# Modulated graph transformer layer: label attention, self-attention and MLP

A Trainium2 kernel in raw Bass, and a series of changes to it. Each change is traced through the code, then its result is given.

The kernel runs a transformer layer over 64 graphs of 64 nodes with 256 features, taken as 16 groups of four graphs (NG = 16) or 32 half-group tiles (NT = 32). Three phases follow each other and overlap at their seams: `gat` attends from nodes to the first 20 nodes of their graph, `att` is self-attention within a graph, and `mlp` is the gated feed-forward part. Each engine has its own written program: sync issues the DMAs, the tensor engine fills the eight banks of `PS`, the vector and scalar engines read and evacuate them, and Pool works on SBUF only. Buffers such as `q1`, `k1`, `Kd1`, `Vd1`, `h` and `gt` are doubled by `g % 2`, and many products are summed from high and low halves. All order between engines comes from semaphores, and most wait values count groups, tiles or DMA increments.

## The inputs

The reference program's inputs, by name, type and shape:

~~~text
x: float32 [64, 64, 256]
cond_1024: float32 [64, 256]
mask_BxSxSx11_ik0: int32 [64, 64, 64, 11]
L0_cond_W_self: float32 [256, 512]
L0_cond_b_self: float32 [256]
L0_cond_w_bias: float32 [11]
L0_cond_b_bias: float32 []
L0_cond_Wq: float32 [2, 256, 256]
L0_cond_bq: float32 [2, 256]
L0_cond_Wk: float32 [2, 256, 256]
L0_cond_bk: float32 [2, 256]
L0_cond_Wout: float32 [2, 16, 16, 256]
L0_cond_bout: float32 [2, 256]
L1_cond_Wqkv: float32 [256, 768]
L1_cond_bqkv: float32 [768]
L1_cond_Wproj: float32 [256, 256]
L1_cond_bproj: float32 [256]
L1_cond_W1: float32 [256, 1024]
L1_cond_b1: float32 [1024]
L1_cond_W2: float32 [1024, 256]
L1_cond_b2: float32 [256]
L1_cond_Wt: float32 [256, 1536]
L1_cond_bt: float32 [1536]
L1_cond_g1: float32 [256]
L1_cond_be1: float32 [256]
L1_cond_g2: float32 [256]
L1_cond_be2: float32 [256]
~~~

## The kernel

This version passes the check below. Parts that the changes do not touch are left out, as marked.

~~~python
from contextlib import ExitStack
import numpy as np
import concourse.bass as bass
import concourse.mybir as mybir
F32 = mybir.dt.float32
F32R = mybir.dt.float32r
I32 = mybir.dt.int32
ALU = mybir.AluOpType
ACT = mybir.ActivationFunctionType
AX = mybir.AxisListType
NB = 64
N = 64
T = NB * N
M = 20
L = 11
GB = 4
GT = GB * N
NG = NB // GB
NT = 2 * NG
NEG = -9000000000000000.0
EPS = 1e-05
VEC = {}
# ... lines 23 to 27 left out
NV = _at
ROWS = ("bself", "bo0", "bo1", "btg1", "bproj", "btg2", "b2")
HP = 32
VE = 4 * 17
TERMS = ((0, 0), (0, 1), (1, 0))
def build(nc, xT, x, adj, condT, wSx_in, wSq_in, wL0, wT, wA, wM1, wM2, vecs, rows, ident_in, out):
    def dram(name, shape):
        t = nc.dram_tensor(name, shape, F32)
# ... lines 36 to 39 left out
    with ctx:
        def sem(name):
            return ctx.enter_context(nc.semaphore(name))
        def sems(name, n):
            return [sem(f"{name}{i}") for i in range(n)]
        PS = ctx.enter_context(nc.psum_tensor("PS", [128, 8, 512], F32))
        def sb(name, shape, dt=F32, on=ctx):
            return on.enter_context(nc.sbuf_tensor(name, shape, dt))
# ... lines 48 to 52 left out
        X = sb("X", [128, NT, 256])
# ... lines 54 to 128 left out
        TP = Xw[:, 1536:2048].rearrange("p (c b) -> p c b", c=8)
# ... lines 130 to 144 left out
        s_warm, s_setup, s_wql, s_bo, s_si, s_silu, s_tp, s_ab, s_gs, s_qs = (
            sem(n) for n in ("s_warm", "s_setup", "s_wql", "s_bo", "s_si", "s_silu", "s_tp", "s_ab", "s_gs", "s_qs"))
        s_nz, s_sf, s_l2, s_l3, s_l4, s_bias, s_sb, s_mx, s_kr, s_rec, s_o, s_x1 = (
            sem(n) for n in ("s_nz", "s_sf", "s_l2", "s_l3", "s_l4", "s_bias", "s_sb", "s_mx", "s_kr", "s_rec", "s_o",
                             "s_x1"))
        s_bs, s_ba, s_be, s_xn, s_k1, s_m1x, s_d1, s_rc1, s_o1, s_y, s_gh, s_gl, s_y2 = (
            sem(n) for n in ("s_bs", "s_ba", "s_be", "s_xn", "s_k1", "s_m1x", "s_d1", "s_rc1", "s_o1", "s_y", "s_gh",
                             "s_gl", "s_y2"))
        s_ce, s_q4, s_wqh, s_adf, s_sfT, s_v0, s_q0, s_p, s_pt, s_wah, s_w1h, s_w2h = (
            sem(n) for n in ("s_ce", "s_q4", "s_wqh", "s_adf", "s_sfT", "s_v0", "s_q0", "s_p", "s_pt", "s_wah", "s_w1h", "s_w2h"))
        s_v1d = sem("s_v1d")
        d_t2 = sem("d_t2")
        s_hf, s_q1, s_v1, s_e1, s_pt1, s_ot, s_g = (
            sem(n) for n in ("s_hf", "s_q1", "s_v1", "s_e1", "s_pt1", "s_ot", "s_g"))
        s_half, s_sfh, s_sfl, s_zk, s_zv, s_vo, s_zk1, s_zv1, s_vo1, s_l1, s_sub, s_oa, s_us, s_u, s_wal, s_w1l, s_w2l = (
            sem(n) for n in ("s_half", "s_sfh", "s_sfl", "s_zk", "s_zv", "s_vo", "s_zk1", "s_zv1", "s_vo1", "s_l1", "s_sub", "s_oa", "s_us",
                             "s_u", "s_wal", "s_w1l", "s_w2l"))
        s_pw, s_hh, s_hl, s_xb, s_x2, s_oh, s_ol, s_xb2, s_x3 = (
            sem(n) for n in ("s_pw", "s_hh", "s_hl", "s_xb", "s_x2", "s_oh", "s_ol", "s_xb2", "s_x3"))
        def v(name, c=0, w=1):
            a = VEC[name][0] + c
# ... lines 166 to 184 left out
        def _(e):
            def load_x(g):
                e.dma_start(xs[g % 3][:, :, :], xTv[:, :, g * GT:(g + 1) * GT]).then_inc(d_x[g % 3], 16)
            def load_adj(g):
                e.dma_start(ad[:, :, :], adjv[:, 2 * g:2 * g + 2, :]).then_inc(d_ad, 16)
            def load_query(g):
                q4 = qb_mem[g * GB:(g + 1) * GB, :].rearrange("(i b) f -> b i f", b=2)
                for b in range(2):
                    e.dma_start(qbt[64 * b:64 * b + 64, :, :], q4[b].unsqueeze(0).to_broadcast([64, 2, 256])
                                ).then_inc(d_qb, 16)
            def load_gate(g, b):
                q4 = gate_mem[g * GB:(g + 1) * GB, 0:512].rearrange("(i b) f -> b i f", b=2)
                e.dma_start(gt[g % 2][64 * b:64 * b + 64, :, :], q4[b].unsqueeze(0).to_broadcast([64, 2, 512])
                            ).then_inc(d_gt[g % 2], 16)
            def load_gate_mlp(g):
                q4 = gate_mem[g * GB:(g + 1) * GB, 512:1024].rearrange("(i b) f -> b i f", b=2)
                for b in range(2):
                    e.dma_start(gtm[g % 2][64 * b:64 * b + 64, :, :], q4[b].unsqueeze(0).to_broadcast([64, 2, 512])
                                ).then_inc(d_gtm[g % 2], 16)
            def store(g):
# ... lines 205 to 207 left out
            def gat(s):
                if 1 <= s < NG - 2:
                    e.wait_ge(s_self, 2 * s)
                    load_x(s + 2)
                if 2 <= s < NG - 1:
                    e.wait_ge(s_sf, 2 * s + 2)
                    load_query(s + 1)
                if 2 <= s <= NG + 1:
                    g = s - 2
                    if g == 2:
                        e.wait_ge(s_bo, 2)
                    if g == 3:
                        e.wait_ge(s_ab, 8)
                    e.dma_start(X[:, 2 * g:2 * g + 2, :], xv[:, 2 * g:2 * g + 2, :]).then_inc(d_xt[g % 2], 16)
                if 2 <= s < NG:
                    e.wait_ge(s_adf, s)
                    load_adj(s)
                if s % 2 and 3 <= s < 10:
                    k = s // 2 - 1
                    if k == 0:
                        e.wait_ge(s_wql, 1)
                    e.dma_start(wAs[:, :, k * 256:(k + 1) * 256], wA[:, :, k * 256:(k + 1) * 256]).then_inc(d_q[k], 16)
                if 1 <= s <= NG:
                    g = s - 1
                    e.wait_ge(s_kr, g // 2 + 1)
                    if g >= 2:
                        e.wait_ge(s_S, 2 * (g - 1))
                    if g < 2:
                        e.wait_ge(s_zk, 2)
                    for k in range(8):
                        e.dma_start(Kd0[g % 2][16 * k:16 * k + 16, :, :, 20 * (k % 4):20 * (k % 4) + 20].rearrange(
                            "p c b m -> p (c b) m"), Kr[16 * k:16 * k + 16, g % 2, :, :].rearrange(
                                "p c (b m) -> p (c b) m", m=M)).then_inc(d_kd0[g % 2], 16)
                if s == 1:
                    e.wait_ge(s_adf, 1)
                    load_adj(1)
                if s == 3:
                    e.wait_ge(s_gs, 2)
                    e.dma_start(gate_mem, gS).then_inc(d_gm, 16)
                if s == 5:
                    e.wait_ge(d_gm, 16)
            def scatter(g, part):
                if g == 0:
                    e.wait_ge(s_zk1, 2)
                if g >= 2:
                    e.wait_ge(s_S1, 2 * (g - 1))
                for k in range(4 * part, 4 * part + 4):
                    e.dma_start(Kd1[g % 2][16 * k:16 * k + 16, :, :, 64 * (k % 2):64 * (k % 2) + 64].rearrange(
                        "p c b k -> p (c b) k"), k1[g % 2][16 * k:16 * k + 16, :, :].rearrange(
                            "p c (b k) -> p (c b) k", k=N)).then_inc(d_kd1[g % 2], 16)
            def att(s):
                if 5 <= s <= NG + 2:
                    e.wait_ge(s_x2, s - 4)
                    load_gate(s - 3, 0)
                if s < NG:
                    e.wait_ge(s_k1, s + 1)
                if 3 <= s < 7:
                    k = s - 3
                    e.dma_start(wm1[:, :, k * 256:(k + 1) * 256], wM1[:, :, k * 256:(k + 1) * 256]).then_inc(d_m1[k], 16)
                if 8 <= s < 12:
                    k = s - 8
                    e.dma_start(wm2[:, 2 * k:2 * k + 2, :], wM2[:, 2 * k:2 * k + 2, :]).then_inc(d_m2[k], 16)
                if s == 12 or s == 14:
                    load_gate_mlp(s // 2 - 6)
                if s < NG:
                    scatter(s, 0)
                if 5 <= s <= NG + 2:
                    load_gate(s - 3, 1)
                if s < NG:
                    scatter(s, 1)
                if s == 2:
                    e.wait_ge(s_x1, NT)
                    for g in range(2):
                        load_gate(g, 0)
                        load_gate(g, 1)
            def mlp(s):
                if s <= NG:
                    e.wait_ge(s_x3, 2 * (s - 2))
                    load_gate_mlp(s - 1)
                store(s - 2)
            e.dma_start(cT, condT.rearrange("(c p) b -> p c b", p=128)).then_inc(d_c, 16)
# ... lines 289 to 293 left out
            load_x(1)
            e.dma_start(wG[:, :, 0:512], wL0[:, :, 512:1024]).then_inc(d_gk, 16)
            e.dma_start(wG[:, :, 512:1024], wL0[:, :, 1024:1536]).then_inc(d_gv, 16)
            e.dma_start(wqs, wL0[:, :, 0:512]).then_inc(d_gq, 16)
            load_adj(0)
            load_x(2)
            e.dma_start(wt[:, :, 0:768], wT[:, :, 0:768]).then_inc(d_t, 16)
            e.wait_ge(s_qs, 1)
            e.dma_start(qb_mem, qS).then_inc(d_qbm, 16)
            e.dma_start(wt[:, :, 768:1536], wT[:, :, 768:1536]).then_inc(d_t2, 16)
            e.dma_start(rowB, rows[3:7, :].rearrange("k f -> (k f)").unsqueeze(0).to_broadcast([64, 1024])
                        ).then_inc(d_rows, 16)
            e.dma_start(boB[:, :], rows[0, :].unsqueeze(0).to_broadcast([128, 256])).then_inc(d_rows, 16)
            e.dma_start(boT, rows[1:3, :].rearrange("k f -> (k f)").unsqueeze(0).to_broadcast([128, 512])
                        ).then_inc(d_rows, 16)
            e.wait_ge(d_qbm, 16)
            load_query(2)
            for s in range(NG + 2):
                gat(s)
            e.wait_ge(s_k1, 1)
            scatter(0, 0)
            scatter(0, 1)
            for s in range(1, NG + 3):
                att(s)
            for g in range(2):
                e.wait_ge(s_x3, 2 * g + 2)
                load_gate_mlp(g + 2)
                store(g)
            store(2)
            for s in range(5, NG + 2):
                mlp(s)
            e.wait_ge(d_out, 16 * NT)
        @block.tensor
        def _(e):
# ... lines 328 to 398 left out
            def queries(g, d):
                if g == 0:
                    e.wait_ge(s_wql, 1)
                e.wait_ge(s_sfl, g + 1)
                if d and g % 2 == 0:
# ... lines 404 to 433 left out
            def weights_turned(g, i):
                e.wait_ge(s_p, 2 * g + i + 1)
                if i:
                    e.wait_ge(s_pt, 4 * g + 2)
                elif g:
                    e.wait_ge(s_o, 2 * g)
                p = t0[i][:, :, :, :].rearrange("p k h m -> p (k h m)")
                for r in range(2):
                    for c in range(4):
                        k = 4 * r + c
                        a = turn(PS[:, 6 + r, c * 128:(c + 1) * 128], p[:, k * 128:(k + 1) * 128])
                    a.then_inc(s_T, 1)
            def outputs(g, i):
                e.wait_ge(s_pt, 2 * (2 * g + i + 1))
                e.wait_ge(s_v0, g + 1)
                if g == 0:
                    e.wait_ge(s_vo, 4)
                if i == 0:
                    e.wait_ge(s_sb, 2 * g + 2)
                elif g == NG - 1:
                    e.wait_ge(s_k1, 2)
                    e.wait_ge(s_v1, 1)
                for r in range(2):
                    for c in range(4):
                        for b in range(2):
                            a = e.matmul(PS[64 * b:64 * b + 64, outputs_bank(g, i, r), c * VE:(c + 1) * VE],
                                         PT0[i][:, r, c * 128 + 64 * b:c * 128 + 64 * b + 64],
                                         Vd0[g % 2][:, 2 * i + b, 4 * r + c, :], start=True, stop=True)
                a.then_inc(s_O, 1)
            def modulation():
                e.wait_ge(d_t, 16)
                e.wait_ge(s_silu, 1)
                e.wait_ge(s_q4, 4)
                for k, m in enumerate((0, 1, 2, 3, 6, 7, 8, 9)):
                    if m == 6:
                        e.wait_ge(d_t2, 16)
                    for j in range(2):
                        a = e.matmul(PS[:, 4, k * 64:(k + 1) * 64], wt[:, j, m * 128:(m + 1) * 128], cE[:, j, :],
                                     start=j == 0, stop=j == 1)
                a.then_inc(s_mod, 1)
                for k, m in enumerate((2, 5)):
                    for j in range(2):
                        a = e.matmul(PS[0:64, 5, k * 256:(k + 1) * 256], cE[:, j, :], wt[:, j, m * 256:(m + 1) * 256],
                                     start=j == 0, stop=j == 1)
                a.then_inc(s_gatem, 1)
            def gat(s):
# ... lines 480 to 514 left out
                if s == 1:
                    modulation()
            def turn_norm(n):
                e.wait_ge(s_xn, 2 * n + 2)
                if n:
                    e.wait_ge(s_hf, n)
                    if n == NG + 2:
                        e.wait_ge(s_y, NG - 2)
                else:
                    e.wait_ge(s_v0, NG - 1)
                for i in range(2):
                    for c in range(2):
                        a = turn(PS[:, 3, c * GT + i * 128:c * GT + (i + 1) * 128], xn[n % 2][:, i, c * 128:(c + 1) * 128])
                a.then_inc(s_th, 1)
            def scores1(g, i):
                if i == 0:
                    e.wait_ge(s_q1, g + 1)
                    e.wait_ge(d_kd1[g % 2], 128 * (g // 2 + 1))
                    if g:
                        e.wait_ge(s_pt1, 2 * g)
                    else:
                        e.wait_ge(s_o, NT - 1)
                        e.wait_ge(s_pt, 4 * NG)
                else:
                    e.wait_ge(s_d1, 2 * g + 1)
                for c in range(2):
                    for b in range(2):
                        for r in range(4):
                            a = e.matmul(PS[64 * b:64 * b + 64, 4 + r, c * 128:(c + 1) * 128],
                                         q1[g % 2][32 * r:32 * r + 32, c, (2 * i + b) * N:(2 * i + b + 1) * N],
                                         Kd1[g % 2][32 * r:32 * r + 32, c, 2 * i + b, :], start=True, stop=True)
                a.then_inc(s_S1, 1)
            def keys1(g):
                e.wait_ge(s_hl, g + 1)
                if g == 0:
                    e.wait_ge(s_wal, 4)
                    e.wait_ge(s_q0, 2 * NG - 1)
                elif g >= 5:
                    e.wait_ge(s_y, g - 4)
                else:
                    e.wait_ge(s_k1, g)
                    if g == 2:
                        e.wait_ge(s_o, NT)
                for c in range(2):
                    a = product(PS[:, 0, c * GT:(c + 1) * GT],
                                lambda p, j: wAr[:, p, j, 256 + c * 128:256 + (c + 1) * 128],
                                lambda p, j: h[g % 2][:, p, j, :], 2)
                a.then_inc(s_K1, 1)
            def queries1(g):
                e.wait_ge(s_hl, g + 1)
                if g >= 3:
                    e.wait_ge(s_ot, g - 2)
                elif g:
                    e.wait_ge(s_q1, g)
                else:
                    e.wait_ge(s_q0, 2 * NG)
                for c in range(2):
                    a = product(PS[:, 1, c * GT:(c + 1) * GT], lambda p, j: wAr[:, p, j, c * 128:(c + 1) * 128],
                                lambda p, j: h[g % 2][:, p, j, :], 2)
                a.then_inc(s_Q1, 1)
            def values1(g):
                if g == 0:
                    e.wait_ge(s_v0, NG)
                elif g >= 2:
                    e.wait_ge(s_o1, 2 * (g - 1))
                else:
                    e.wait_ge(s_v1, 1)
                    e.wait_ge(s_o, NT)
                for i in range(2):
                    a = product(PS[:, 2, i * 256:(i + 1) * 256], lambda p, j: h[g % 2][:, p, j, i * 128:(i + 1) * 128],
                                lambda q, j: wAr[:, q, j, 768:1024], 2)
                a.then_inc(s_V1, 1)
            def weights_turned1(g, i):
                t = 2 * g + i
                e.wait_ge(s_e1, t + 1)
                if i == 0:
                    e.wait_ge(s_d1, t + 2)
                p = E1[i][:, :, :].rearrange("p h k -> p (h k)")
                for k in range(8):
                    a = turn(PS[:, 4 + 2 * i + k // 4, k % 4 * 128:(k % 4 + 1) * 128], p[:, k * 128:(k + 1) * 128])
                a.then_inc(s_T1, 1)
            def outputs1(g, i):
                t = 2 * g + i
                e.wait_ge(s_pt1, t + 1)
                if i == 0 and g < NG - 1:
                    e.wait_ge(s_v1, g + 2)
                    e.wait_ge(s_v1d, g + 1)
                else:
                    e.wait_ge(s_o1, t)
                if t == NT - 2:
                    e.wait_ge(s_ot, NG - 1)
                for p in range(8):
                    for q in range(4):
                        a = e.matmul(PS[32 * q:32 * q + 32, 2, 34 * p:34 * p + 34], PT1[i][:, p, 32 * q:32 * q + 32],
                                     Vd1[g % 2][:, 2 * i + q // 2, p, :], start=True, stop=True)
                a.then_inc(s_O1, 1)
# ... lines 611 to 620 left out
            def projection(g):
                e.wait_ge(s_ol, g + 1)
                if g < NG - 4:
                    e.wait_ge(s_k1, g + 5)
                elif g == NG - 4:
                    e.wait_ge(s_hf, NG + 2)
# ... lines 627 to 632 left out
                for i in range(2):
                    for j in range(2):
                        for p, q in TERMS:
                            a = e.matmul(PS[:, projection_bank(g), i * 256:(i + 1) * 256], oT[:, q, j, i * 128:(i + 1) * 128],
                                         wAr[:, p, j, 512:768], start=j == 0 and p + q == 0, stop=j == 1 and p == 1)
                a.then_inc(s_pj, 1)
            def att(s):
                a = s - 2
                if s == 3:
                    outputs1(a - 1, 0)
                    scores1(a, 0)
                else:
                    scores1(a, 0)
                    outputs1(a - 1, 0)
                if s < NG:
                    keys1(s)
                else:
                    hidden(0, 0)
                turn_norm(s + 1)
                scores1(a, 1)
                outputs1(a - 1, 1)
                queries1(s - 1)
                if s > 3:
                    values1(s - 1)
                weights_turned1(a, 0)
                weights_turned1(a, 1)
                if s == 3:
                    values1(s - 1)
                if a >= 2:
                    projection(a - 2)
                turn_outputs(a - 1)
            def hidden(g, q):
# ... lines 665 to 669 left out
                if g:
                    if g == 1 and q < 2:
                        e.wait_ge(s_pt1, NT)
                    else:
                        e.wait_ge(s_g, 8 * (g - 1) + 2 * q + 2)
# ... lines 675 to 678 left out
                else:
                    e.wait_ge(s_pt1, NT - 1)
                for c in range(2):
                    m = 2 * q + c
# ... lines 683 to 700 left out
            def mlp(s):
                if s < NG:
                    turn_norm(NG + s)
                for k in range(2):
                    if 1 <= s <= NG:
                        hidden(s - 1, 2 * k)
                        hidden(s - 1, 2 * k + 1)
                    if s >= 2:
                        second(s - 2, k)
# ... lines 710 to 724 left out
            keys1(0)
            queries1(0)
            scores(NG - 1, 0)
            turn_norm(2)
            values1(0)
            outputs(NG - 2, 1)
            scores(NG - 1, 1)
            weights_turned(NG - 1, 0)
            keys1(1)
            outputs(NG - 1, 0)
            weights_turned(NG - 1, 1)
            turn_norm(3)
            scores1(0, 0)
            outputs(NG - 1, 1)
            queries1(1)
            scores1(0, 1)
            values1(1)
            keys1(2)
            weights_turned1(0, 0)
            weights_turned1(0, 1)
            for s in range(3, NG + 1):
                att(s)
            scores1(NG - 1, 0)
            outputs1(NG - 2, 0)
            hidden(0, 1)
            scores1(NG - 1, 1)
            outputs1(NG - 2, 1)
            projection(NG - 3)
            weights_turned1(NG - 1, 0)
# ... lines 754 to 786 left out
        def _(e):
# ... lines 788 to 800 left out
            def soften(g, i):
                t = 2 * g + i
                t3 = t0[i][:, :, :, 0:M]
                e.wait_ge(s_S, t + 1)
                e.wait_ge(s_bias, t + 1)
                e.tensor_tensor(t3, PS[:, 4:6, :].rearrange("p r (d x) -> p (r d) x", d=2)[:, :, 0:160].rearrange(
                    "p k (h m) -> p k h m", m=M), bias[g % 2][i][:, :, :].rearrange("p r (d m) -> p (r d) m", d=2)
                    .unsqueeze(2).to_broadcast([128, 4, 8, M]), ALU.add).then_inc(s_sb, 1)
                e.wait_ge(s_sb, t + 1)
                e.tensor_reduce(mx0[i][:, :], t3.rearrange("p k h m -> p (k h) m"), AX.X, ALU.max).then_inc(s_mx, 1)
# ... lines 811 to 818 left out
            def weigh_last():
                e.wait_ge(s_O, NT)
                for r in range(2):
                    acc = PS[:, 2 * r, 0:272].rearrange("p (h e) -> p h e", e=17)
                    a = e.reciprocal(rec0[1][:, r, :], acc[:, :, 16])
                a.then_inc(s_rec, 1)
                e.wait_ge(s_rec, NT)
                e.wait_ge(s_oa, NT - 2)
                for r in range(2):
                    acc = PS[:, 2 * r, 0:272].rearrange("p (h e) -> p h e", e=17)
                    a = e.tensor_tensor(o0[1][:, r, :, :].rearrange("p d (h e) -> p (d h) e", e=16), acc[:, :, 0:16],
                                    spread(rec0[1][:, r, :], 16), ALU.mult)
                a.then_inc(s_o, 1)
            def rectify(g, i):
                t = 2 * g + i
                e.wait_ge(s_u, t + 1)
                e.wait_ge(d_xt[g % 2], 16 * (g // 2 + 1))
                e.scalar_tensor_tensor(out=X[:, t, :], in0=u0[i][:, :], scalar=0.0, in1=X[:, t, :], op0=ALU.max,
                                       op1=ALU.add).then_inc(s_x1, 1)
            def keys(g):
                e.wait_ge(s_K, g // 2 + 1)
# ... lines 840 to 880 left out
            def scales(n):
                e.wait_ge(s_tp, 2)
                A, B, gn, be, sh = ((mA1, mB1, "g1", "be1", 0), (mA2, mB2, "g2", "be2", 4))[n]
                e.tensor_scalar(TP[:, sh + 2:sh + 4, :], TP[:, sh + 2:sh + 4, :], 1.0, None, ALU.add).then_inc(s_ab, 1)
                e.wait_ge(s_ab, 4 * n + 1)
                e.tensor_tensor(A[:, :, :], TP[:, sh + 2:sh + 4, :], spread(v(gn, 0, 2), 64), ALU.mult).then_inc(s_ab, 1)
                e.tensor_tensor(B[:, :, :], TP[:, sh + 2:sh + 4, :], spread(v(be, 0, 2), 64), ALU.mult).then_inc(s_ab, 1)
                e.wait_ge(s_ab, 4 * n + 3)
                e.tensor_tensor(B[:, :, :], B[:, :, :], TP[:, sh:sh + 2, :], ALU.add).then_inc(s_ab, 1)
            def output_biases():
                e.tensor_tensor(boB[:, :], boB[:, :], boT[:, 0:256], ALU.add).then_inc(s_bo, 1)
                e.wait_ge(s_bo, 1)
                e.tensor_tensor(boB[:, :], boB[:, :], boT[:, 256:512], ALU.add).then_inc(s_bo, 1)
            def prepare():
                e.wait_ge(d_vec, 16)
# ... lines 896 to 904 left out
            def gat(s):
# ... lines 906 to 911 left out
                if s == 1:
                    e.wait_ge(s_qbm, 1)
                    e.tensor_copy(qS, PS[0:64, 3, 0:256]).then_inc(s_qs, 1)
                    e.wait_ge(s_wqh, 1)
                    e.tensor_tensor(wqr[:, 1, :, :], wqs, wqr[:, 0, :, :], ALU.subtract).then_inc(s_wql, 1)
                    prepare()
                if 0 <= a < NG:
# ... lines 919 to 953 left out
            def statistics(n):
                g = n % NG
                for i in range(2):
                    if n < NG:
                        e.wait_ge(s_x1, 2 * g + i + 1)
                    else:
                        e.wait_ge(s_x2, g + 1)
                    e.bn_stats(st[i][:, :], X[:, 2 * g + i, :]).then_inc(s_bs, 1)
                for i in range(2):
                    e.wait_ge(s_bs, 2 * n + i + 1)
                    e.bn_aggr(mv[n % 2][:, i, :], st[i][:, :]).then_inc(s_ba, 1)
                e.wait_ge(s_ba, 2 * n + 2)
                e.tensor_scalar(mv[n % 2][:, :, 1], mv[n % 2][:, :, 1], EPS, None, ALU.add).then_inc(s_be, 1)
            def normalize(n):
                e.wait_ge(s_pw, n + 1)
                if n >= 2:
                    e.wait_ge(s_th, n - 1)
                for i in range(2):
                    e.tensor_scalar(xn[n % 2][:, i, :], X[:, 2 * (n % NG) + i, :], mv[n % 2][:, i, 0:1], rs[n % 2][:, i:i + 1],
                                    ALU.subtract, ALU.mult).then_inc(s_xn, 1)
# ... lines 974 to 980 left out
            def difference(g, i):
                e.wait_ge(s_m1x, 2 * g + i + 1)
                e.tensor_tensor(E1[i][:, :, :].rearrange("p (r h) k -> p r h k", r=4), scores_of(), spread(by_row_tile(mx1[i]), N),
                                ALU.subtract).then_inc(s_d1, 1)
            def keys1(g):
                e.wait_ge(s_K1, g + 1)
                if g >= 2:
                    e.wait_ge(d_kd1[g % 2], 128 * (g // 2))
                e.tensor_tensor(k1[g % 2][:, :, :], PS[:, 0, :].rearrange("p (c t) -> p c t", c=2),
                                spread(v("bqkv", 2, 2), GT), ALU.add).then_inc(s_k1, 1)
            def odd_values1(g):
                e.wait_ge(s_V1, g + 1)
                for o in range(2):
                    a = e.tensor_copy(
                        Vd1[g % 2][64 * o:64 * o + 64, 1:4:2, :, 17 * o:17 * o + 16],
                        PS[64:128, 2, :].rearrange("p (i x) -> p i x", i=2)[:, :, 128 * o:128 * o + 128]
                        .rearrange("p i (k e) -> p i k e", e=16))
                a.then_inc(s_v1d, 1)
            def weigh1(g, i):
                t = 2 * g + i
# ... lines 1001 to 1006 left out
            def gate(g):
                e.wait_ge(s_pj, g + 1)
                e.wait_ge(d_gt[g % 2], 32 * (g // 2 + 1))
                if g:
                    e.wait_ge(s_x2, g)
                e.tensor_tensor(y1[:, :, :], PS[:, projection_bank(g), :].rearrange("p (i f) -> p i f", i=2), gt[g % 2][:, :, 0:256],
                                ALU.mult).then_inc(s_y, 1)
            def att(s):
# ... lines 1015 to 1022 left out
                else:
                    weigh1(a - 1, 1)
                    difference(a, 1)
                if s < NG:
                    keys1(s)
                statistics(s + 2)
                if s == 3:
                    normalize(s + 2)
                    odd_values1(s - 1)
                    rectify(NG - 1, 0)
                    rectify(NG - 1, 1)
                else:
                    odd_values1(s - 1)
                    normalize(s + 2)
                if a >= 2:
                    gate(a - 2)
            def split_hidden(g, q):
                n = 4 * g + q
                if n == 0:
                    e.wait_ge(s_w2l, 4)
# ... lines 1043 to 1045 left out
                elif g:
                    e.wait_ge(s_S1, NT)
                at = g2[g % 2]
                e.tensor_copy(at[:, 0, 2 * q:2 * q + 2, :], g32[q % 2][:, :, :]).then_inc(s_gh, 1)
# ... lines 1050 to 1052 left out
            def gate2(g, i):
# ... lines 1054 to 1059 left out
                if t == NT - 1:
                    e.wait_ge(s_xb2, NT)
                    e.wait_ge(s_y2, NT)
                    e.wait_ge(s_x3, NT - 1)
                    e.tensor_tensor(X[:, t, :], X[:, t, :], y2[i][:, :], ALU.add).then_inc(s_x3, 1)
            def mlp(s):
                if 1 <= s <= NG:
                    split_hidden(s - 1, 0)
                    split_hidden(s - 1, 1)
                if s < NG - 1:
                    statistics(NG + s + 1)
                if s >= 2:
                    gate2(s - 2, 0)
                if 1 <= s <= NG:
                    split_hidden(s - 1, 2)
                if s < NG - 1:
                    normalize(NG + s + 1)
                if 1 <= s <= NG:
                    split_hidden(s - 1, 3)
                if s >= 2:
                    gate2(s - 2, 1)
# ... lines 1081 to 1087 left out
                    a = e.memset(Vd0[i][HP * r:HP * r + M, :, :, 17 * r + 16:17 * r + 17], 1.0)
                a.then_inc(s_vo, 1)
            gat(0)
            for s in range(1, NG + 1):
                gat(s)
            normalize(3)
            keys1(0)
            soften(NG - 1, 0)
            rectify(NG - 3, 1)
            weigh(NG - 2, 1)
            soften(NG - 1, 1)
            keys1(1)
            weigh(NG - 1, 0)
            rectify(NG - 2, 0)
            maximum(0, 0)
            difference(0, 0)
            weigh_last()
            rectify(NG - 2, 1)
            maximum(0, 1)
            difference(0, 1)
            odd_values1(1)
            keys1(2)
            statistics(4)
            normalize(4)
            for s in range(3, NG + 1):
                att(s)
            maximum(NG - 1, 0)
            difference(NG - 1, 0)
            weigh1(NG - 2, 0)
# ... lines 1117 to 1155 left out
        def _(e):
            def exps(g, i):
                t3 = t0[i][:, :, :, 0:M].rearrange("p k h m -> p (k h) m")
                e.wait_ge(s_sub, 2 * g + i + 1)
                e.activation(t3, t3, ACT.Exp).then_inc(s_p, 1)
# ... lines 1161 to 1180 left out
            def weights_turned(g, i):
                for r in range(2):
                    e.wait_ge(s_T, 4 * g + 2 * i + r + 1)
                    e.activation(PT0[i][:, r, :], PS[:, 6 + r, :], ACT.Copy).then_inc(s_pt, 1)
# ... lines 1185 to 1197 left out
            def gat(s):
# ... lines 1199 to 1229 left out
                if s % 2 == 0 and 4 <= s < 12:
                    k = s // 2 - 2
                    e.wait_ge(d_q[k], 16)
                    e.activation(wAr[:, 0, :, k * 256:(k + 1) * 256], wAs[:, :, k * 256:(k + 1) * 256], ACT.Copy
                                 ).then_inc(s_wah, 1)
            def modulate(n):
                A, B = (mA1, mB1) if n < NG else (mA2, mB2)
                g = n % NG
                e.wait_ge(s_th, n + 1)
                if n == 0:
                    e.wait_ge(s_ab, 8)
                for c in range(2):
                    for b in range(GB):
                        k = g * GB + b
                        a = e.activation(hf[n % 2][:, c, b * N:(b + 1) * N], PS[:, 3, c * GT + b * N:c * GT + (b + 1) * N],
                                         ACT.Identity, bias=B[:, c, k:k + 1], scale=A[:, c, k:k + 1])
                a.then_inc(s_hf, 1)
            def exps1(g, i):
                e.wait_ge(s_d1, 2 * g + i + 1)
                e.activation(E1[i][:, :, :], E1[i][:, :, :], ACT.Exp).then_inc(s_e1, 1)
            def queries1(g):
                e.wait_ge(s_Q1, g + 1)
                for c in range(2):
                    a = e.activation(q1[g % 2][:, c, :], PS[:, 1, c * GT:(c + 1) * GT], ACT.Identity,
                                     bias=bqs[:, 4 + c:5 + c], scale=0.25)
                a.then_inc(s_q1, 1)
            def values1(g):
                e.wait_ge(s_V1, g + 1)
                if g == 0:
                    e.wait_ge(s_vo1, 2)
                for o in range(2):
                    for b in range(1 if g else 2):
                        a = e.activation(
                            Vd1[g % 2][64 * o:64 * o + 64, b:4:2, :, 17 * o:17 * o + 16],
                            PS[64 * b:64 * b + 64, 2, :].rearrange("p (i x) -> p i x", i=2)[:, :, 128 * o:128 * o + 128]
                            .rearrange("p i (k e) -> p i k e", e=16), ACT.Copy)
                a.then_inc(s_v1, 1)
            def weights_turned1(g, i):
                e.wait_ge(s_T1, 2 * g + i + 1)
                e.activation(PT1[i][:, :, :], PS[:, 4 + 2 * i:6 + 2 * i, :].rearrange("p r (k t) -> p (r k) t", t=128), ACT.Copy
                             ).then_inc(s_pt1, 1)
            def outputs1(g):
                e.wait_ge(s_R1, g + 1)
                if g:
                    e.wait_ge(s_ol, g)
                for c in range(2):
                    a = e.activation(oTf[:, c, :], PS[:, turned_outputs_bank(g), c * GT:(c + 1) * GT], ACT.Identity, bias=v("bqkv", 4 + c))
                a.then_inc(s_ot, 1)
            def att(s):
                a = s - 2
                exps1(a, 0)
                modulate(s + 1)
                if s == 3:
                    exps1(a, 1)
                    queries1(s - 1)
                else:
                    queries1(s - 1)
                    exps1(a, 1)
                weights_turned1(a, 0)
                weights_turned1(a, 1)
                values1(s - 1)
                outputs1(a - 1)
                if 4 <= s < 8:
                    k = s - 4
                    e.wait_ge(d_m1[k], 16)
                    e.activation(w1r[:, 0, :, k * 256:(k + 1) * 256], wm1[:, :, k * 256:(k + 1) * 256], ACT.Copy
                                 ).then_inc(s_w1h, 1)
                if 9 <= s < 13:
                    k = s - 9
                    e.wait_ge(d_m2[k], 16)
                    e.activation(w2r[:, 0, 2 * k:2 * k + 2, :], wm2[:, 2 * k:2 * k + 2, :], ACT.Copy).then_inc(s_w2h, 1)
# ... lines 1301 to 1308 left out
            def mlp(s):
                if s < NG:
                    modulate(NG + s)
                if 1 <= s <= NG:
                    for q in range(4):
                        gelus(s - 1, q)
# ... lines 1315 to 1327 left out
            modulate(1)
            queries1(0)
            modulate(2)
            exps(NG - 1, 0)
            values1(0)
            weights_turned(NG - 1, 0)
            exps(NG - 1, 1)
            weights_turned(NG - 1, 1)
            modulate(3)
            exps1(0, 0)
            queries1(1)
            values1(1)
            exps1(0, 1)
            weights_turned1(0, 0)
            weights_turned1(0, 1)
            for s in range(3, NG + 1):
                att(s)
            exps1(NG - 1, 0)
            exps1(NG - 1, 1)
            weights_turned1(NG - 1, 0)
            weights_turned1(NG - 1, 1)
            outputs1(NG - 2)
            for q in range(4):
                gelus(0, q)
# ... lines 1352 to 1366 left out
        def _(e):
# ... lines 1368 to 1374 left out
            def label_products(g):
                for i in range(2):
# ... lines 1377 to 1382 left out
                    e.tensor_tensor(tmp[i][:, :, :], adf[:, i, :].rearrange("p (m l) -> p m l", l=L),
                                    v("wb", 0, L).unsqueeze(1).to_broadcast([128, 40, L]), ALU.mult).then_inc(s_l1, 1)
            def difference(g, i):
                t3 = t0[i][:, :, :, 0:M].rearrange("p k h m -> p (k h) m")
                e.wait_ge(s_mx, 2 * g + i + 1)
                e.tensor_tensor(t3, t3, spread(mx0[i][:, :], M), ALU.subtract).then_inc(s_sub, 1)
            def gather(g, i):
# ... lines 1390 to 1393 left out
                if t >= 2:
                    e.wait_ge(s_x1, t - 1)
                e.tensor_tensor(u, o[:, :, 0, :, :], o[:, :, 1, :, :], ALU.add).then_inc(s_oa, 1)
                e.wait_ge(s_oa, t + 1)
                e.tensor_tensor(u0[i][:, :], u0[i][:, :], sft[g % 4][:, i, :], ALU.add).then_inc(s_us, 1)
                if t == 0:
                    e.wait_ge(s_bo, 2)
                e.wait_ge(s_us, t + 1)
                e.tensor_tensor(u0[i][:, :], u0[i][:, :], boB[:, :], ALU.add).then_inc(s_u, 1)
            def gat(s):
# ... lines 1404 to 1429 left out
                if 0 <= a < NG:
                    gather(a, 0)
            def root(n):
                e.wait_ge(s_be, n + 1)
                e.tensor_tensor(rs[n % 2][:, :], mv[n % 2][:, :, 1], half[:, :], ALU.pow).then_inc(s_pw, 1)
            def halves(n):
                e.wait_ge(s_hf, n + 1)
                if 2 <= n <= NG + 1:
                    e.wait_ge(s_V1, n - 1)
                e.tensor_copy(h[n % 2][:, 0, :, :], hf[n % 2][:, :, :]).then_inc(s_hh, 1)
                e.wait_ge(s_hh, n + 1)
                e.tensor_tensor(h[n % 2][:, 1, :, :], hf[n % 2][:, :, :], h[n % 2][:, 0, :, :], ALU.subtract).then_inc(s_hl, 1)
# ... lines 1442 to 1448 left out
            def bias(g):
                e.wait_ge(d_gt[g % 2], 32 * (g // 2 + 1))
                e.wait_ge(s_xn, 2 * g + 2)
                e.tensor_tensor(X[:, 2 * g:2 * g + 2, :], X[:, 2 * g:2 * g + 2, :], gt[g % 2][:, :, 256:512], ALU.add
                                ).then_inc(s_xb, 1)
            def residual(g):
                e.wait_ge(s_xb, g + 1)
                e.wait_ge(s_y, g + 1)
                e.tensor_tensor(X[:, 2 * g:2 * g + 2, :], X[:, 2 * g:2 * g + 2, :], y1[:, :, :], ALU.add
                                ).then_inc(s_x2, 1)
            def att(s):
                a = s - 2
                if 2 <= a <= NG + 1:
                    bias(a - 2)
                if s == 3:
                    root(s + 2)
                    halves(s + 1)
                else:
                    halves(s + 1)
                    root(s + 2)
                if 2 <= a <= NG + 1:
                    residual(a - 2)
                if 1 <= a <= NG:
                    output_halves(a - 1)
                if 4 <= s < 8:
                    k = s - 4
                    e.wait_ge(s_w1h, k + 1)
                    e.tensor_tensor(w1r[:, 1, :, k * 256:(k + 1) * 256], wm1[:, :, k * 256:(k + 1) * 256],
                                    w1r[:, 0, :, k * 256:(k + 1) * 256], ALU.subtract).then_inc(s_w1l, 1)
                if 9 <= s < 13:
                    k = s - 9
                    e.wait_ge(s_w2h, k + 1)
                    e.tensor_tensor(w2r[:, 1, 2 * k:2 * k + 2, :], wm2[:, 2 * k:2 * k + 2, :], w2r[:, 0, 2 * k:2 * k + 2, :],
                                    ALU.subtract).then_inc(s_w2l, 1)
            def bias2(g):
                for i in range(2):
                    t = 2 * g + i
                    e.wait_ge(d_gtm[g % 2], 32 * (g // 2 + 1))
                    e.wait_ge(s_xn, NT + 2 * g + 2)
                    e.tensor_tensor(X[:, t, :], X[:, t, :], gtm[g % 2][:, i, 256:512], ALU.add).then_inc(s_xb2, 1)
            def residual2(g):
# ... lines 1490 to 1495 left out
            def mlp(s):
                if s < NG:
                    halves(NG + s)
                bias2(s - 2)
                if s < NG - 1:
                    root(NG + s + 1)
                residual2(s - 2)
# ... lines 1503 to 1545 left out
def kernel(**inputs):
# ... lines 1547 to 1586 left out
    args = [nc.dram_tensor(k, w.shape, mybir.dt.from_np(w.dtype), kind="ExternalInput").ap() for k, w in arrays.items()]
    out = nc.dram_tensor("out_0", (T, 256), F32, kind="ExternalOutput").ap()
# ... lines 1589 to 1592 left out
~~~

## The check

Each version is built for the chip and then run in the instruction-level simulator with its race detector on. The run must end, and the outputs must be finite and agree with the reference within bounds. A version can fail by a data race (a PSUM bank conflict among them), a semaphore race, a deadlock, NaN or inf, wrong values, a read of memory that it has not written, or a refusal by the build. The simulator fills memory that was never written with NaN and refuses most reads of bytes that still belong to an earlier tile.

## Change 1, to the kernel above

~~~diff
--- before.py
+++ after.py
@@ -192,10 +192,11 @@
                 for b in range(2):
                     e.dma_start(qbt[64 * b:64 * b + 64, :, :], q4[b].unsqueeze(0).to_broadcast([64, 2, 256])
                                 ).then_inc(d_qb, 16)
-            def load_gate(g, b):
+            def load_gate(g):
                 q4 = gate_mem[g * GB:(g + 1) * GB, 0:512].rearrange("(i b) f -> b i f", b=2)
-                e.dma_start(gt[g % 2][64 * b:64 * b + 64, :, :], q4[b].unsqueeze(0).to_broadcast([64, 2, 512])
-                            ).then_inc(d_gt[g % 2], 16)
+                for b in range(2):
+                    e.dma_start(gt[g % 2][64 * b:64 * b + 64, :, :], q4[b].unsqueeze(0).to_broadcast([64, 2, 512])
+                                ).then_inc(d_gt[g % 2], 16)
             def load_gate_mlp(g):
                 q4 = gate_mem[g * GB:(g + 1) * GB, 512:1024].rearrange("(i b) f -> b i f", b=2)
                 for b in range(2):
@@ -222,11 +223,6 @@
                 if 2 <= s < NG:
                     e.wait_ge(s_adf, s)
                     load_adj(s)
-                if s % 2 and 3 <= s < 10:
-                    k = s // 2 - 1
-                    if k == 0:
-                        e.wait_ge(s_wql, 1)
-                    e.dma_start(wAs[:, :, k * 256:(k + 1) * 256], wA[:, :, k * 256:(k + 1) * 256]).then_inc(d_q[k], 16)
                 if 1 <= s <= NG:
                     g = s - 1
                     e.wait_ge(s_kr, g // 2 + 1)
@@ -241,24 +237,29 @@
                 if s == 1:
                     e.wait_ge(s_adf, 1)
                     load_adj(1)
+                if 3 <= s < 7:
+                    k = s - 3
+                    if k == 0:
+                        e.wait_ge(s_wql, 1)
+                    e.dma_start(wAs[:, :, k * 256:(k + 1) * 256], wA[:, :, k * 256:(k + 1) * 256]).then_inc(d_q[k], 16)
                 if s == 3:
                     e.wait_ge(s_gs, 2)
                     e.dma_start(gate_mem, gS).then_inc(d_gm, 16)
                 if s == 5:
                     e.wait_ge(d_gm, 16)
-            def scatter(g, part):
+            def scatter(g):
                 if g == 0:
                     e.wait_ge(s_zk1, 2)
                 if g >= 2:
                     e.wait_ge(s_S1, 2 * (g - 1))
-                for k in range(4 * part, 4 * part + 4):
+                for k in range(8):
                     e.dma_start(Kd1[g % 2][16 * k:16 * k + 16, :, :, 64 * (k % 2):64 * (k % 2) + 64].rearrange(
                         "p c b k -> p (c b) k"), k1[g % 2][16 * k:16 * k + 16, :, :].rearrange(
                             "p c (b k) -> p (c b) k", k=N)).then_inc(d_kd1[g % 2], 16)
             def att(s):
                 if 5 <= s <= NG + 2:
                     e.wait_ge(s_x2, s - 4)
-                    load_gate(s - 3, 0)
+                    load_gate(s - 3)
                 if s < NG:
                     e.wait_ge(s_k1, s + 1)
                 if 3 <= s < 7:
@@ -270,16 +271,11 @@
                 if s == 12 or s == 14:
                     load_gate_mlp(s // 2 - 6)
                 if s < NG:
-                    scatter(s, 0)
-                if 5 <= s <= NG + 2:
-                    load_gate(s - 3, 1)
-                if s < NG:
-                    scatter(s, 1)
+                    scatter(s)
                 if s == 2:
                     e.wait_ge(s_x1, NT)
-                    for g in range(2):
-                        load_gate(g, 0)
-                        load_gate(g, 1)
+                    load_gate(0)
+                    load_gate(1)
             def mlp(s):
                 if s <= NG:
                     e.wait_ge(s_x3, 2 * (s - 2))
@@ -311,8 +307,7 @@
             for s in range(NG + 2):
                 gat(s)
             e.wait_ge(s_k1, 1)
-            scatter(0, 0)
-            scatter(0, 1)
+            scatter(0)
             for s in range(1, NG + 3):
                 att(s)
             for g in range(2):
@@ -638,12 +633,8 @@
                 a.then_inc(s_pj, 1)
             def att(s):
                 a = s - 2
-                if s == 3:
-                    outputs1(a - 1, 0)
-                    scores1(a, 0)
-                else:
-                    scores1(a, 0)
-                    outputs1(a - 1, 0)
+                scores1(a, 0)
+                outputs1(a - 1, 0)
                 if s < NG:
                     keys1(s)
                 else:
@@ -1028,9 +1019,9 @@
                 statistics(s + 2)
                 if s == 3:
                     normalize(s + 2)
-                    odd_values1(s - 1)
                     rectify(NG - 1, 0)
                     rectify(NG - 1, 1)
+                    odd_values1(s - 1)
                 else:
                     odd_values1(s - 1)
                     normalize(s + 2)
@@ -1336,10 +1327,10 @@
             modulate(3)
             exps1(0, 0)
             queries1(1)
-            values1(1)
             exps1(0, 1)
             weights_turned1(0, 0)
             weights_turned1(0, 1)
+            values1(1)
             for s in range(3, NG + 1):
                 att(s)
             exps1(NG - 1, 0)
~~~

The change issues both halves of load_gate and scatter together, loads wAs in gat steps 3 to 6, and reorders calls in the tensor, vector and scalar engines' programs. Two things are to be checked: whether the bytes of wAs have no reader left when each of the four loads is issued, and whether values1(1), now after weights_turned1(0, 1), can still raise s_v1 for outputs1(0, 0).

`wAs` is filled in four pieces of 256 columns, each counted by its own `d_q[k]`. The wait that the code places on these loads is `e.wait_ge(s_wql, 1)` at `k == 0`. The vector engine raises `s_wql` in step 1 with the subtraction that reads `wqs`, after waiting for `s_wqh`. The loads move from steps 3, 5, 7, 9 to steps 3, 4, 5, 6, all behind that wait in the sync program. The scalar copies read piece k at steps 4, 6, 8, 10, once `d_q[k]` is 16. Each load follows the release and precedes its reader.

`outputs1(0, 0)` waits for `s_pt1` at 1, `s_v1` at 2 and `s_v1d` at 1. Ahead of the scalar `values1(1)` now stand `weights_turned1(0, 0)` and `weights_turned1(0, 1)`, needing `s_T1` at 1 and 2. The tensor engine raises both, and `s_V1` at 2, before `att(3)`. `scores1(1, 0)`, now first in `att(3)`, needs `s_pt1` at 2, `s_q1` at 2 from `queries1(1)`, and 128 from the eight DMAs of `scatter(1)`. None of these waits on `outputs1(0, 0)`, so `s_v1` reaches 2.

Verdict: it passes the check.

Result: the version passed the check.

## Change 2, on top of change 1

This one passes the check and is taken as given; some later changes start from it.

~~~diff
--- before.py
+++ after.py
@@ -248,6 +248,7 @@
                 if s == 5:
                     e.wait_ge(d_gm, 16)
             def scatter(g):
+                e.wait_ge(s_k1, g + 1)
                 if g == 0:
                     e.wait_ge(s_zk1, 2)
                 if g >= 2:
@@ -261,7 +262,11 @@
                     e.wait_ge(s_x2, s - 4)
                     load_gate(s - 3)
                 if s < NG:
-                    e.wait_ge(s_k1, s + 1)
+                    scatter(s)
+                if s == 2:
+                    e.wait_ge(s_x1, NT)
+                    load_gate(0)
+                    load_gate(1)
                 if 3 <= s < 7:
                     k = s - 3
                     e.dma_start(wm1[:, :, k * 256:(k + 1) * 256], wM1[:, :, k * 256:(k + 1) * 256]).then_inc(d_m1[k], 16)
@@ -270,12 +275,6 @@
                     e.dma_start(wm2[:, 2 * k:2 * k + 2, :], wM2[:, 2 * k:2 * k + 2, :]).then_inc(d_m2[k], 16)
                 if s == 12 or s == 14:
                     load_gate_mlp(s // 2 - 6)
-                if s < NG:
-                    scatter(s)
-                if s == 2:
-                    e.wait_ge(s_x1, NT)
-                    load_gate(0)
-                    load_gate(1)
             def mlp(s):
                 if s <= NG:
                     e.wait_ge(s_x3, 2 * (s - 2))
@@ -306,7 +305,6 @@
             load_query(2)
             for s in range(NG + 2):
                 gat(s)
-            e.wait_ge(s_k1, 1)
             scatter(0)
             for s in range(1, NG + 3):
                 att(s)
@@ -1017,14 +1015,8 @@
                 if s < NG:
                     keys1(s)
                 statistics(s + 2)
-                if s == 3:
-                    normalize(s + 2)
-                    rectify(NG - 1, 0)
-                    rectify(NG - 1, 1)
-                    odd_values1(s - 1)
-                else:
-                    odd_values1(s - 1)
-                    normalize(s + 2)
+                odd_values1(s - 1)
+                normalize(s + 2)
                 if a >= 2:
                     gate(a - 2)
             def split_hidden(g, q):
@@ -1082,9 +1074,9 @@
             for s in range(1, NG + 1):
                 gat(s)
             normalize(3)
-            keys1(0)
             soften(NG - 1, 0)
             rectify(NG - 3, 1)
+            keys1(0)
             weigh(NG - 2, 1)
             soften(NG - 1, 1)
             keys1(1)
@@ -1098,6 +1090,8 @@
             difference(0, 1)
             odd_values1(1)
             keys1(2)
+            rectify(NG - 1, 0)
+            rectify(NG - 1, 1)
             statistics(4)
             normalize(4)
             for s in range(3, NG + 1):
@@ -1270,12 +1264,8 @@
                 a = s - 2
                 exps1(a, 0)
                 modulate(s + 1)
-                if s == 3:
-                    exps1(a, 1)
-                    queries1(s - 1)
-                else:
-                    queries1(s - 1)
-                    exps1(a, 1)
+                queries1(s - 1)
+                exps1(a, 1)
                 weights_turned1(a, 0)
                 weights_turned1(a, 1)
                 values1(s - 1)
~~~

## Change 3, on top of change 2

~~~diff
--- before.py
+++ after.py
@@ -295,7 +295,7 @@
             e.dma_start(wt[:, :, 0:768], wT[:, :, 0:768]).then_inc(d_t, 16)
             e.wait_ge(s_qs, 1)
             e.dma_start(qb_mem, qS).then_inc(d_qbm, 16)
-            e.dma_start(wt[:, :, 768:1536], wT[:, :, 768:1536]).then_inc(d_t2, 16)
+            e.dma_start(wt[:, :, 768:1536], wT[:, :, 768:1536]).then_inc(d_t, 16)
             e.dma_start(rowB, rows[3:7, :].rearrange("k f -> (k f)").unsqueeze(0).to_broadcast([64, 1024])
                         ).then_inc(d_rows, 16)
             e.dma_start(boB[:, :], rows[0, :].unsqueeze(0).to_broadcast([128, 256])).then_inc(d_rows, 16)
~~~

The change makes the load of the second half of wt increment d_t in place of d_t2. Two things are to be checked: whether the wait on d_t at 16 in modulation shows that wt[:, :, 0:768] has landed, and whether the wait on d_t2 at 16 before m == 6 is met by an increment elsewhere in the kernel.

Both loads of `wt` now end in `.then_inc(d_t, 16)`. Between them the sync engine waits only for `s_qs` at 1, which the vector engine raises when `qS` is copied. That wait shows neither that the first load has landed nor that the tensor engine has passed `e.wait_ge(d_t, 16)` in `modulation`, so both DMAs can be in flight before that wait. The Trainium skill's page "DMA: Bandwidth & Descriptors" says that a DMA's 16 arrives as separate increments from its engines, and that two DMAs in flight on one semaphore can fill a count together. `d_t` runs to 32, and the value 16 can come from either load or from a mixture. The wait therefore does not show that `wt[:, :, 0:768]` is there: a semaphore race on `d_t`, with m = 0 to 3 able to read unfinished columns.

The wait `e.wait_ge(d_t2, 16)` before `m == 6` remains, while the edited line held the 16 that it counted. This is a second fault, which would stop the tensor engine. It stands in the fifth pass of the loop; the `d_t` wait is the first line of `modulation` and is met first.

Verdict: it fails with a semaphore race.

Result: the version failed with a semaphore race.

~~~text
SemaphoreRace: PE (I-812) waits for semaphore $108 d_t >= 16, which can be met by SP (I-64) (incremented it to 16) and also by SP (I-67) (incremented it to 32): on hardware the wait may pass after either.
~~~

## Change 4, on top of change 1

~~~diff
--- before.py
+++ after.py
@@ -1324,13 +1324,14 @@
             weights_turned(NG - 1, 0)
             exps(NG - 1, 1)
             weights_turned(NG - 1, 1)
+            queries1(1)
+            exps1(0, 0)
             modulate(3)
-            exps1(0, 0)
-            queries1(1)
             exps1(0, 1)
             weights_turned1(0, 0)
             weights_turned1(0, 1)
             values1(1)
+            queries1(2)
             for s in range(3, NG + 1):
                 att(s)
             exps1(NG - 1, 0)
@@ -1451,12 +1452,8 @@
                 a = s - 2
                 if 2 <= a <= NG + 1:
                     bias(a - 2)
-                if s == 3:
-                    root(s + 2)
-                    halves(s + 1)
-                else:
-                    halves(s + 1)
-                    root(s + 2)
+                halves(s + 1)
+                root(s + 2)
                 if 2 <= a <= NG + 1:
                     residual(a - 2)
                 if 1 <= a <= NG:
~~~

The change reorders queries1(1), exps1(0, 0) and modulate(3) on the scalar engine, adds queries1(2) before its att loop, and puts halves before root at every att step. Two things are to be checked: whether root(5) can still raise s_pw for normalize(5) after the waits of halves(4), and whether s_q1 and PS bank 1 stay in step with the groups across the queries1 calls.

Pool's `att(3)` now runs `halves(4)` before `root(5)`. `halves(4)` waits for `s_hf` at 5 and `s_V1` at 3. The first comes from `modulate(4)` after `turn_norm(4)`, which needs `s_xn` at 10, reached by `normalize(4)`. The second comes from `values1(2)`, which needs `s_o1` at 2, the two outputs of group 0. `normalize(5)` brings `s_xn` to 12, a value that `turn_norm(5)` awaits in `att(4)`. So `root(5)` can still raise `s_pw` to 6.

The scalar program calls `queries1(2)` before the loop, and `att(3)` calls `queries1(s - 1)`, which is `queries1(2)` again. Both wait for `s_Q1` at 3 and both write `q1[0]`. The waits between them, `s_d1` at 3 and 4 and `s_th` at 5, lead back to `scores1(1, 0)`, `scores1(1, 1)` and `turn_norm(4)`, all issued by the tensor engine before its own `queries1(2)`. None confirms the first write; `s_q1` at 3 is awaited by `scores1(2, 0)` in `att(4)`. The second write of `q1[0]` is unordered against the first: a data race. The extra increment is a later fault, since it takes `s_q1` to 4 without group 3.

Verdict: it fails with a data race.

Result: the version failed with a data race.

~~~text
RaceCondition: Single-core race (core 0)
WRITE(q10) without proper synchronization with prior op WRITE(q10) which is Activation instruction #329, but this WRITE is only synchronized with Activation instructions through #328.
Prior Instruction I-11159 : ACT Activation wait:S[s_Q1]>=3 out=[dt.float32@q10_set:[[512, 128], [1, 256]]] in=[dt.float32@PS_set+512:[[4096, 128], [1, 256]], dt.float32@bqs_set+4:[[6, 128], [1, 1]], 0.25, 0] func=ActivationFunctionType.Identity 
Current Instruction I-11175 : ACT Activation wait:S[s_Q1]>=3 out=[dt.float32@q10_set:[[512, 128], [1, 256]]] in=[dt.float32@PS_set+512:[[4096, 128], [1, 256]], dt.float32@bqs_set+4:[[6, 128], [1, 1]], 0.25, 0] func=ActivationFunctionType.Identity 
~~~

## Change 5, on top of change 2

~~~diff
--- before.py
+++ after.py
@@ -153,7 +153,6 @@
         s_ce, s_q4, s_wqh, s_adf, s_sfT, s_v0, s_q0, s_p, s_pt, s_wah, s_w1h, s_w2h = (
             sem(n) for n in ("s_ce", "s_q4", "s_wqh", "s_adf", "s_sfT", "s_v0", "s_q0", "s_p", "s_pt", "s_wah", "s_w1h", "s_w2h"))
         s_v1d = sem("s_v1d")
-        d_t2 = sem("d_t2")
         s_hf, s_q1, s_v1, s_e1, s_pt1, s_ot, s_g = (
             sem(n) for n in ("s_hf", "s_q1", "s_v1", "s_e1", "s_pt1", "s_ot", "s_g"))
         s_half, s_sfh, s_sfl, s_zk, s_zv, s_vo, s_zk1, s_zv1, s_vo1, s_l1, s_sub, s_oa, s_us, s_u, s_wal, s_w1l, s_w2l = (
@@ -262,11 +261,7 @@
                     e.wait_ge(s_x2, s - 4)
                     load_gate(s - 3)
                 if s < NG:
-                    scatter(s)
-                if s == 2:
-                    e.wait_ge(s_x1, NT)
-                    load_gate(0)
-                    load_gate(1)
+                    e.wait_ge(s_k1, s + 1)
                 if 3 <= s < 7:
                     k = s - 3
                     e.dma_start(wm1[:, :, k * 256:(k + 1) * 256], wM1[:, :, k * 256:(k + 1) * 256]).then_inc(d_m1[k], 16)
@@ -275,6 +270,12 @@
                     e.dma_start(wm2[:, 2 * k:2 * k + 2, :], wM2[:, 2 * k:2 * k + 2, :]).then_inc(d_m2[k], 16)
                 if s == 12 or s == 14:
                     load_gate_mlp(s // 2 - 6)
+                if s < NG:
+                    scatter(s)
+                if s == 2:
+                    e.wait_ge(s_x1, NT)
+                    load_gate(0)
+                    load_gate(1)
             def mlp(s):
                 if s <= NG:
                     e.wait_ge(s_x3, 2 * (s - 2))
@@ -292,10 +293,9 @@
             e.dma_start(wqs, wL0[:, :, 0:512]).then_inc(d_gq, 16)
             load_adj(0)
             load_x(2)
-            e.dma_start(wt[:, :, 0:768], wT[:, :, 0:768]).then_inc(d_t, 16)
+            e.dma_start(wt, wT).then_inc(d_t, 16)
             e.wait_ge(s_qs, 1)
             e.dma_start(qb_mem, qS).then_inc(d_qbm, 16)
-            e.dma_start(wt[:, :, 768:1536], wT[:, :, 768:1536]).then_inc(d_t2, 16)
             e.dma_start(rowB, rows[3:7, :].rearrange("k f -> (k f)").unsqueeze(0).to_broadcast([64, 1024])
                         ).then_inc(d_rows, 16)
             e.dma_start(boB[:, :], rows[0, :].unsqueeze(0).to_broadcast([128, 256])).then_inc(d_rows, 16)
@@ -458,8 +458,6 @@
                 e.wait_ge(s_silu, 1)
                 e.wait_ge(s_q4, 4)
                 for k, m in enumerate((0, 1, 2, 3, 6, 7, 8, 9)):
-                    if m == 6:
-                        e.wait_ge(d_t2, 16)
                     for j in range(2):
                         a = e.matmul(PS[:, 4, k * 64:(k + 1) * 64], wt[:, j, m * 128:(m + 1) * 128], cE[:, j, :],
                                      start=j == 0, stop=j == 1)
@@ -591,7 +589,8 @@
                 e.wait_ge(s_pt1, t + 1)
                 if i == 0 and g < NG - 1:
                     e.wait_ge(s_v1, g + 2)
-                    e.wait_ge(s_v1d, g + 1)
+                    if g >= 1:
+                        e.wait_ge(s_v1d, g)
                 else:
                     e.wait_ge(s_o1, t)
                 if t == NT - 2:
@@ -633,16 +632,18 @@
                 a = s - 2
                 scores1(a, 0)
                 outputs1(a - 1, 0)
-                if s < NG:
+                if 3 < s < NG:
                     keys1(s)
-                else:
+                elif s == NG:
                     hidden(0, 0)
                 turn_norm(s + 1)
                 scores1(a, 1)
                 outputs1(a - 1, 1)
-                queries1(s - 1)
                 if s > 3:
+                    queries1(s - 1)
                     values1(s - 1)
+                else:
+                    keys1(s)
                 weights_turned1(a, 0)
                 weights_turned1(a, 1)
                 if s == 3:
@@ -722,15 +723,16 @@
             keys1(1)
             outputs(NG - 1, 0)
             weights_turned(NG - 1, 1)
-            turn_norm(3)
+            queries1(1)
             scores1(0, 0)
             outputs(NG - 1, 1)
-            queries1(1)
+            turn_norm(3)
             scores1(0, 1)
             values1(1)
             keys1(2)
             weights_turned1(0, 0)
             weights_turned1(0, 1)
+            queries1(2)
             for s in range(3, NG + 1):
                 att(s)
             scores1(NG - 1, 0)
@@ -1088,7 +1090,6 @@
             rectify(NG - 2, 1)
             maximum(0, 1)
             difference(0, 1)
-            odd_values1(1)
             keys1(2)
             rectify(NG - 1, 0)
             rectify(NG - 1, 1)
@@ -1243,7 +1244,7 @@
                 if g == 0:
                     e.wait_ge(s_vo1, 2)
                 for o in range(2):
-                    for b in range(1 if g else 2):
+                    for b in range(2 if g < 2 else 1):
                         a = e.activation(
                             Vd1[g % 2][64 * o:64 * o + 64, b:4:2, :, 17 * o:17 * o + 16],
                             PS[64 * b:64 * b + 64, 2, :].rearrange("p (i x) -> p i x", i=2)[:, :, 128 * o:128 * o + 128]
@@ -1264,7 +1265,8 @@
                 a = s - 2
                 exps1(a, 0)
                 modulate(s + 1)
-                queries1(s - 1)
+                if s > 3:
+                    queries1(s - 1)
                 exps1(a, 1)
                 weights_turned1(a, 0)
                 weights_turned1(a, 1)
@@ -1314,13 +1316,14 @@
             weights_turned(NG - 1, 0)
             exps(NG - 1, 1)
             weights_turned(NG - 1, 1)
+            queries1(1)
+            exps1(0, 0)
             modulate(3)
-            exps1(0, 0)
-            queries1(1)
             exps1(0, 1)
             weights_turned1(0, 0)
             weights_turned1(0, 1)
             values1(1)
+            queries1(2)
             for s in range(3, NG + 1):
                 att(s)
             exps1(NG - 1, 0)
@@ -1441,12 +1444,8 @@
                 a = s - 2
                 if 2 <= a <= NG + 1:
                     bias(a - 2)
-                if s == 3:
-                    root(s + 2)
-                    halves(s + 1)
-                else:
-                    halves(s + 1)
-                    root(s + 2)
+                halves(s + 1)
+                root(s + 2)
                 if 2 <= a <= NG + 1:
                     residual(a - 2)
                 if 1 <= a <= NG:
~~~

The change loads wt whole, gives values1(1) entirely to the scalar engine, shifts the s_v1d wait, and moves queries1(2), keys1(3), turn_norm(3) and some DMA issues. Two things are to be checked: whether PS bank 2 is fully copied into Vd1 before each outputs1(g, 0) overwrites it, and whether the earlier queries1(2) keeps q1[0] and PS bank 1 ordered against their other users.

When `outputs1(g, 0)` with g < 15 is issued, PS bank 2 holds the result of `values1(g + 1)`. For g = 0, `for b in range(2 if g < 2 else 1)` makes the scalar engine copy partitions 0 to 63 and 64 to 127 into `Vd1[1]`, and the last of four copies raises `s_v1` to 2, the awaited count. From group 2 on, `odd_values1` takes partitions 64 to 127. Its first call is now `odd_values1(2)`, so `odd_values1(g + 1)` brings `s_v1d` to g, up to 14 for group 15. Waiting for g and g + 2 covers both copies.

The tensor engine's `queries1(2)` follows `scores1(0, 0)` and `scores1(0, 1)`, the readers of `q1[0]`, and waits for `s_q1` at 2, so bank 1 has been read. The scalar write waits for `s_Q1` at 3; the Trainium skill's page "TensorE: Matmul & The Clock Gate" has matmuls complete in program order, so both reads are over. Both engines skip the call at s = 3, so it runs once on each. `scores1(2, 0)` waits for `s_q1` at 3, and `queries1(3)` for `s_ot` at 1, raised behind that copy.

Verdict: it passes the check.

Result: the version passed the check.
